# A change to a kernel

A Trainium2 kernel in Tile. Each change is traced through the code before it is run; then its result is given, and at the end why.

## The inputs

From the reference program:

~~~python
kernel_name = 'mk_gnn_preln_d1_gnn_r8_c1a144'
def setup_inputs(seed: int=0):
    np.random.seed(seed)
    _w = jnp.asarray
    def _rec_inputs():
        import jax
        import jax.numpy as jnp
        _gk = jax.random.key(seed)
        x = -0.0005121 + 1.001 * jax.random.normal(jax.random.fold_in(_gk, 1), (12500, 64), jnp.float32)
        _s = jax.random.randint(jax.random.fold_in(_gk, 2), (200000,), 0, 12500, jnp.int32)
        _d = jax.random.randint(jax.random.fold_in(_gk, 3), (200000,), 0, 12500, jnp.int32)
        _loop = jnp.arange(12500, dtype=jnp.int32)
        src = jnp.concatenate([_s, _d, _loop])
        dst = jnp.concatenate([_d, _s, _loop])
        _o = jnp.argsort(dst, stable=True)
        src = src[_o]
        dst = dst[_o]
        edge_attr_32 = -9.77346e-05 + 0.999888 * jax.random.normal(jax.random.fold_in(_gk, 12), (412500, 32), jnp.float32)
        return (x, src, dst, edge_attr_32)
    x, src, dst, edge_attr_32 = _rec_inputs()
    def _L0_gnn_setup():
        import jax, jax.numpy as jnp
        import numpy as np
        N_NODES = 6250
        N_EDGES = 200000
        NODE_DIM = 64
        EDGE_DIM = 32
        UNITS = 64
        def _glorot(key, shape):
            fan_in, fan_out = (shape[0], shape[1])
            lim = jnp.sqrt(6.0 / (fan_in + fan_out))
            return jax.random.uniform(key, shape, jnp.float32, -lim, lim)
        key = jax.random.key(seed)
        ks = jax.random.split(key, 16)
        msg_in = 2 * NODE_DIM + EDGE_DIM
        upd_in = NODE_DIM + UNITS
        return {'node_features': jax.random.normal(ks[0], (N_NODES, NODE_DIM), jnp.float32), 'edge_features': jax.random.normal(ks[1], (N_EDGES, EDGE_DIM), jnp.float32), 'senders': jax.random.randint(ks[2], (N_EDGES,), 0, N_NODES, jnp.int32), 'receivers': jnp.sort(jax.random.randint(ks[3], (N_EDGES,), 0, N_NODES, jnp.int32)), 'W1': _glorot(ks[4], (msg_in, UNITS)), 'b1': jnp.zeros((UNITS,), jnp.float32), 'W2': _glorot(ks[5], (UNITS, UNITS)), 'b2': jnp.zeros((UNITS,), jnp.float32), 'Wa1': _glorot(ks[6], (msg_in, UNITS)), 'ba1': jnp.zeros((UNITS,), jnp.float32), 'Wa2': _glorot(ks[7], (UNITS, 1)), 'ba2': jnp.zeros((1,), jnp.float32), 'Wu1': _glorot(ks[8], (upd_in, UNITS)), 'bu1': jnp.zeros((UNITS,), jnp.float32), 'Wu2': _glorot(ks[9], (UNITS, UNITS)), 'bu2': jnp.zeros((UNITS,), jnp.float32)}
    _L0_gnn_all = _L0_gnn_setup()
    _L0_gnn_in = {k: v for k, v in _L0_gnn_all.items() if k in ('W1', 'b1', 'W2', 'b2', 'Wa1', 'ba1', 'Wa2', 'ba2', 'Wu1', 'bu1', 'Wu2', 'bu2')}
    del _L0_gnn_all
    return {'x': x, 'src': src, 'dst': dst, 'edge_attr_32': edge_attr_32, 'L0_gnn_W1': _L0_gnn_in['W1'], 'L0_gnn_b1': _L0_gnn_in['b1'], 'L0_gnn_W2': _L0_gnn_in['W2'], 'L0_gnn_b2': _L0_gnn_in['b2'], 'L0_gnn_Wa1': _L0_gnn_in['Wa1'], 'L0_gnn_ba1': _L0_gnn_in['ba1'], 'L0_gnn_Wa2': _L0_gnn_in['Wa2'], 'L0_gnn_ba2': _L0_gnn_in['ba2'], 'L0_gnn_Wu1': _L0_gnn_in['Wu1'], 'L0_gnn_bu1': _L0_gnn_in['bu1'], 'L0_gnn_Wu2': _L0_gnn_in['Wu2'], 'L0_gnn_bu2': _L0_gnn_in['bu2']}
~~~

## The kernel

This version passes the check below. Parts that the changes do not touch are left out, as marked.

~~~python
from contextlib import ExitStack
import concourse.bass as bass
import concourse.tile as tile
from concourse import bass_isa, mybir
from concourse._compat import with_exitstack
from concourse.masks import make_identity
F32 = mybir.dt.float32
I32 = mybir.dt.int32
AF = mybir.ActivationFunctionType
ALU = mybir.AluOpType
AX = mybir.AxisListType
ENG = mybir.EngineType
PSUM = bass.MemoryType.PSUM
DRAM = bass.MemoryType.DRAM
P = 128
EP = 128
D = 64
DE = 32
U = 64
C = 2 * U
S1 = U + 1
K = 8
G = 16
R = 32
SHIFT = 8
W = R + SHIFT
WR = 64
H = K // 2
E2 = H * EP
B = 4
ACTS = 6
WINS = 3
NQ = 4
NC = 8
TABLES = 4
RAW = 4
STEP = 24
WARM = 3
ROUND = 12582912.0
WIDE = 128
EPS = 1e-5
NEG = -3.0e38
BIG = 3.0e38
PARTS = [("pair", 4 * C), ("we", C), ("bias", C), ("wu2h", 2 * D), ("wa2", U), ("bu2", D), ("w2b", U), ("wu1a", U), ("wu2", D), ("ba2", 1), ("w_bup", 2 * U), ("bu1", 1)]
HALVED = 3
WHY = "a receiver's number; windows past the last node are padded"
@with_exitstack
def gnn_kernel(ctx: ExitStack, tc: tile.TileContext, n_edges, x, src, dst, dst_row, first, edge,
               weights, out):
    nc = tc.nc
    NB = x.shape[0] // P
    T = src.shape[1]
    NG = T // K
    NP = NB * P
    CB = 14 if NB % 14 == 0 else 2
    full = n_edges // EP
    const = ctx.enter_context(tc.tile_pool(name="const", bufs=1))
    dram = ctx.enter_context(tc.tile_pool(name="dram", bufs=1, space=DRAM))
    ts_d = dram.tile([NP, C], F32, name="ts_d")
    tr_d = dram.tile([NP + WR, C], F32, name="tr_d")
    bu_d = dram.tile([U, NB, P], F32, name="bu_d")
    NT = -(-NB // NC)
    bq_d = dram.tile([NT, P, P // 2 * NC], F32, name="bq_d")
    xb_d = dram.tile([NT, P, NC * D], F32, name="xb_d")
    ident = const.tile([P, P], F32, name="ident")
    make_identity(nc, ident)
    w_all = const.tile([P, sum(n for _, n in PARTS)], F32, name="w_all")
    part, at = {}, 0
# ... lines 69 to 78 left out
    src_full = const.tile([P, T], I32, name="src_sb")
    src_sb = src_full[:EP]
    base_sb = const.tile([1, NG + 1], I32, name="base_sb")
    iota_w = const.tile([P, 2, W], F32, name="iota_w")
    nc.gpsimd.iota(iota_w, pattern=[[-SHIFT, 2], [1, W]], base=0, channel_multiplier=0,
                   allow_small_or_imprecise_dtypes=True)
    iota_p = const.tile([P, 1], F32, name="iota_p")
# ... lines 86 to 88 left out
    real = const.tile([EP, K], F32, name="real")
# ... lines 90 to 92 left out
    unreal = const.tile([EP, K], F32, name="unreal")
    nc.vector.tensor_scalar(unreal, real, 1.0, BIG, op0=ALU.subtract, op1=ALU.mult)
    zero = const.tile([P, P], F32, name="zero")
    nc.vector.memset(zero, 0.0)
    ones = const.tile([P, P], F32, name="ones")
    nc.vector.memset(ones, 1.0)
    starts = list(range(0, NG - 11, B)) + [NG - 11, NG - 9] + list(range(NG - 7, NG))
    NS = len(starts)
    nmax = const.tile([P, NS + 1], F32, name="nmax")
    nc.vector.memset(nmax[:, 0:1], BIG)
    total = const.tile([P, 1], F32, name="total")
    nc.vector.memset(total, 0.0)
    start = const.tile([P, 2], F32, name="start")
    nc.vector.memset(start[:, 0:1], 0.0)
    nc.vector.memset(start[:, 1:2], BIG)
    bases = const.tile([33, NG + 1], I32, name="bases")
    nc.vector.memset(bases[0:1, NG:], 0)
    nc.vector.memset(bases[32:33, NG:], 0)
    acts = [const.tile([EP, K, S1], F32, name=f"acts{i}") for i in range(ACTS)]
    for a in acts:
        nc.vector.memset(a[:, :, U:S1], 1.0)
    wins = [const.tile([P, 2, 2, C], F32, name=f"wins{i}") for i in range(WINS)]
    for w in wins:
        nc.vector.memset(w, 0.0)
    stack = const.tile([2 * D, C], F32, name="stack")
    w2t = const.tile([U, S1], F32, name="w2t")
    w2u = const.tile([S1, 2, U], F32, name="w2u")
    dloc = const.tile([EP, T], F32, name="dloc")
    bj = const.tile([P, NG, 2], F32, name="bj")
    hT = const.tile([2 * D, NB // 2, P], F32, name="hT")
    far = const.tile([EP, 3], F32, name="far")
    wrong = const.tile([EP, 1], I32, name="wrong")
    gather = ctx.enter_context(tc.tile_pool(name="gather", bufs=6))
    with tc.tile_pool(name="node1", bufs=1) as node1, \
            tc.tile_pool(name="node", bufs=2) as node, \
            tc.tile_pool(name="node_ps", bufs=2, space=PSUM) as node_ps:
        x_v = x.rearrange("(p b) d -> p b d", b=NB)
        nc.sync.dma_start(src_full[:, :RAW * K], src[:, :RAW * K])
        raws = [gather.tile([P, K, C], F32, name="gs").rearrange("p k c -> p (k c)").rearrange(
# ... lines 132 to 140 left out
        for c, n in chunks:
            xc = node.tile([P, CB, D], F32, name="xc", bufs=min(len(chunks), 8))[:, :n, :]
# ... lines 143 to 149 left out
        dst_full = node1.tile([P, T], I32, name="dst_sb")
        nc.sync.dma_start(dst_full, dst)
        dst_sb = dst_full[:EP]
        base_full = node1.tile([P, NG], I32, name="base_p")
# ... lines 154 to 156 left out
        pin = tc.keep_in_program_order
        def windows():
# ... lines 159 to 166 left out
            pin(nc.vector.tensor_scalar(bases[32:33, :NG], base_sb[:, :NG], float(W - NP // 2), 0.0,
                                        op0=ALU.add, op1=ALU.max))
            for h in range(2):
                pin(nc.vector.tensor_scalar(bj[:, :, h], base_full, iota_p, float(SHIFT * h),
                                            op0=ALU.add, op1=ALU.add))
            fall = node1.tile([EP, NG - 1], F32, name="fall")
            pin(nc.vector.tensor_tensor(fall, base_p[:, :NG - 1], base_p[:, 1:], ALU.subtract))
            pin(nc.vector.tensor_reduce(far[:, 2:3], fall, AX.X, ALU.max))
        eps = node1.tile([P, 1], F32, name="eps")
        nc.vector.memset(eps, EPS)
        pin(nc.scalar.activation(node1.tile([P, 1], F32, name="spare"), eps, AF.Sqrt))
        xms, sqs, rstds, hs, tss = ({} for _ in range(5))
        def squares(i):
            subtract(i)
            square(i)
        def subtract(i):
            n = chunks[i][1]
            total = node.tile([P, CB], F32, name="total")[:, :n]
            pin(nc.vector.tensor_reduce(total, xcs[i], AX.X, ALU.add))
            xm = xms[i] = xcs[i]
            pin(nc.vector.scalar_tensor_tensor(xm, total[:, :, None].to_broadcast([P, n, D]), -1.0 / D,
                                               xcs[i], op0=ALU.mult, op1=ALU.add))
        def square(i):
            n = chunks[i][1]
            sq = sqs[i] = node.tile([P, CB, D], F32, name="sq", bufs=3)[:, :n, :]
            pin(nc.scalar.activation(sq, xms[i], AF.Square))
        def totals(i):
            n = chunks[i][1]
            rstd = rstds[i] = node.tile([P, CB], F32, name="rstd")[:, :n]
            pin(nc.vector.tensor_reduce(rstd, sqs.pop(i), AX.X, ALU.add))
        def deviation(i):
            pin(nc.scalar.activation(rstds[i], rstds[i], AF.Sqrt, bias=eps, scale=1.0 / D))
        def normal(i):
            n = chunks[i][1]
            rstd = rstds.pop(i)
            pin(nc.vector.reciprocal(rstd, rstd))
            h = hs[i] = node.tile([P, CB, D], F32, name="h")[:, :n, :]
            pin(nc.vector.scalar_tensor_tensor(h, xms.pop(i), 0.0,
                                               rstd[:, :, None].to_broadcast([P, n, D]),
                                               op0=ALU.max, op1=ALU.mult))
        def transpose(i):
            c, nn = chunks[i]
            h = hs.pop(i)
            pts = []
            for b in range(0, nn, 8):
                n = min(8, nn - b)
                pt = node_ps.tile([P, 4, P], F32, name="pt")
                for k in range(n // 2):
                    pin(nc.tensor.transpose(pt[:, k, :], h[:, b + 2 * k:b + 2 * k + 2, :], ident))
                q = (c + b) // 2
                pin(nc.scalar.copy(hT[:, q:q + n // 2, :], pt[:, :n // 2, :]))
        def rows_of(pn, r, c, m):
            for k in range(m // 2):
                for h in range(2):
                    rows = slice(h * D, (h + 1) * D)
                    pin(nc.tensor.matmul(pn[:, h, k, :], hT[rows, c // 2 + k, :],
                                         w_pair[rows, r, h * C:(h + 1) * C], start=True, stop=True))
        def senders(i, first, last):
            c, nn = chunks[i]
            last = min(last, nn)
            if first == 0:
                tss[i] = node.tile([P, CB, C], F32, name="ts")[:, :nn, :]
            ts = tss[i]
            for b in range(first, last, 8):
                m = min(8, last - b)
                pn = node_ps.tile([P, 2, 4, C], F32, name="pn", bufs=3)
                rows_of(pn, 0, c + b, m)
                pin(nc.scalar.copy(ts[:, b:b + m, :].rearrange("p (k h) c -> p h k c", h=2), pn[:, :, :m // 2, :]))
            if last == nn:
                pin(nc.sync.dma_start(
                    ts_d.rearrange("(p b) f -> p b f", b=NB)[:, c:c + nn, :], tss.pop(i)))
        def products():
            w2t_ps = node_ps.tile([P, 4, P], F32, name="pt")[:U, 0, :S1]
            pin(nc.tensor.transpose(w2t_ps, w2b, ident[:S1, :S1]))
            pin(nc.scalar.copy(w2t, w2t_ps))
            w2u_ps = node_ps.tile([P, 4, P], F32, name="pt")[:S1, 0, :U]
            pin(nc.tensor.matmul(w2u_ps, w2t, wu1a, start=True, stop=True))
            pin(nc.scalar.copy(w2u, w2u_ps[:, None, :].to_broadcast([S1, 2, U])))
            for w in wins:
                for r in range(2):
                    rows = slice(WR + r * DE, WR + (r + 1) * DE)
                    pin(nc.scalar.copy(w[rows, :, r, :], we[rows, None, :].to_broadcast([DE, 2, C])))
        RD = 2 * K
        raw_sum, raw_dev = ([node1.tile([P, RD], F32, name=f"{k}{a}") for a in range(RAW // 2)]
# ... lines 251 to 253 left out
        def raw_center(a):
            pin(nc.vector.tensor_reduce(raw_sum[a], flats[a], AX.X, ALU.add))
            pin(nc.vector.scalar_tensor_tensor(flats[a], raw_sum[a][:, :, None].to_broadcast([P, RD, D]), -1.0 / D,
                                               flats[a], op0=ALU.mult, op1=ALU.add))
            sq = raw_sq[a] = node_ps.tile([P, 2, 4, C], F32, name="pn", bufs=3).rearrange(
                "p h k c -> p (h k c)").rearrange("p (r d) -> p r d", d=D)
            pin(nc.scalar.activation(sq, flats[a], AF.Square))
        def raw_total(a):
            pin(nc.vector.tensor_reduce(raw_dev[a], raw_sq.pop(a), AX.X, ALU.add))
            pin(nc.scalar.activation(raw_dev[a], raw_dev[a], AF.Sqrt, bias=eps, scale=1.0 / D))
        def raw_normal(a):
            pin(nc.vector.reciprocal(raw_dev[a], raw_dev[a]))
            pin(nc.vector.scalar_tensor_tensor(flats[a], flats[a], 0.0, raw_dev[a][:, :, None].to_broadcast([P, RD, D]),
                                               op0=ALU.max, op1=ALU.mult))
        def raw_turn(a):
            for r in range(2):
                pt = node_ps.tile([P, 4, P], F32, name="pt")
                for k in range(4):
                    pin(nc.tensor.transpose(pt[:, k, :], raws[a][:, r, 2 * k:2 * k + 2, :], ident))
                pin(nc.scalar.copy(raws[a][:, r, :, :], pt))
# ... lines 274 to 278 left out
        for i in range(nch + 1):
# ... lines 280 to 285 left out
            if i < nch:
                deviation(i)
            if i >= 2 and chunks[i - 2][1] > 8:
                senders(i - 2, 8, CB)
            if i + 2 < nch:
# ... lines 291 to 304 left out
        for c, nn in chunks:
            if c in raw_work:
                raw_work[c]()
            tr = node.tile([P, CB, C], F32, name="tr")[:, :nn, :]
            for b in range(0, nn, 8):
                n = min(8, nn - b)
                pn = node_ps.tile([P, 2, 4, C], F32, name="pn", bufs=3)
# ... lines 312 to 323 left out
def tile_bias(tc, c, first, v, work, ps, bus):
    nc = tc.nc
    pin = tc.keep_in_program_order
    m = min(NC, v["NB"] - c)
    if first:
        bus[c] = work.tile([U, P * NC], F32, name="bu", bufs=1)[:, :P * m]
    elif m <= 4:
        return
    i = 0 if first else 4
    n = min(4, m - i)
    pb = ps.tile([P, 4, P], F32, name="mt")[:, :n // 2, :]
    pin(nc.tensor.matmul(pb, v["w_bup"], v["hT"][:, (c + i) // 2:(c + i + n) // 2, :], start=True, stop=True))
    to = bus[c].rearrange("u (h p b) -> u h p b", h=2, b=m)
    for b in range(i, i + n):
        r = b % 2
        if b >= i + 2 and m // 2 > 1:
            continue
        q = 2 if m // 2 > 1 else 1
        rows = slice(r * U, (r + 1) * U)
        pin(nc.vector.tensor_scalar(
            to[:, :, :, b:b + 2 * q - 1:2],
            pb[rows, (b - i) // 2:(b - i) // 2 + q, :].rearrange("u q (h p) -> u h p q", h=2),
            v["bu1"][rows], None, op0=ALU.add))
def tile_bias_out(tc, c, v, bus):
    m = min(NC, v["NB"] - c)
    for h in range(2):
        tc.nc.sync.dma_start(v["bq_d"][c // NC, h * U:(h + 1) * U, :P // 2 * m],
                             bus[c][:, h * P // 2 * m:(h + 1) * P // 2 * m])
def halves(ap, c, n, h, NB):
    return ap.rearrange("(h p b) d -> h p b d", h=2, b=NB)[h, :, c:c + n, :].rearrange("p (k i) d -> p k (i d)", k=2)
def tile_rest(tc, c, step, v, work, rest):
    nc = tc.nc
    n = min(NC, v["NB"] - c)
    if step == 0:
        xt = rest[c] = work.tile([P, 4 * P], F32, name="xt", bufs=1)[:, :n * D]
        for h in range(2):
            nc.sync.dma_start(xt[:, h * n // 2 * D:(h + 1) * n // 2 * D], halves(v["x"], c, n, h, v["NB"]))
    elif step == 1:
        xv = rest[c].rearrange("p (b d) -> p b d", d=D)
        tc.keep_in_program_order(
            nc.vector.tensor_tensor(xv, xv, v["bu2_r"][:, None, :].to_broadcast([P, n, D]), ALU.add))
    else:
        nc.sync.dma_start(v["xb_d"][c // NC, :, :n * D], rest.pop(c))
def one_pass(tc, n_edges, v):
    nc = tc.nc
    NB, T, NG, NP, NT = (v[k] for k in ("NB", "T", "NG", "NP", "NT"))
# ... lines 370 to 376 left out
    AHEAD = 2
    starts, NS, nmax, total, start, ones, bases, acts, wins, stack, w2u = (
        v[k] for k in ("starts", "NS", "nmax", "total", "start", "ones", "bases", "acts", "wins",
                       "stack", "w2u"))
    batch = [sum(1 for i in starts if i <= g) - 1 for g in range(NG)]
    size = [e - i for i, e in zip(starts, starts[1:] + [NG])]
    pin = tc.keep_in_program_order
    with ExitStack() as ctx:
        keep = ctx.enter_context(tc.tile_pool(name="keep", bufs=1))
        NH = NP // 2
        sums = keep.tile([P, NH + 2 * W], F32, name="sums")
        stand = keep.tile([P, NH + 2 * W], F32, name="stand")
        base_lo, base_hi = bases[0:1], bases[32:33]
        scale = keep.tile([P, NS], F32, name="scale")
        inv = keep.tile([P, 1], F32, name="inv")
        eos = [keep.tile([P, NQ * H * P], F32, name=f"eo{i}") for i in range(2)]
        dbs = keep.tile([P, NQ * H * P], F32, name="dbs")
        hT = v["hT"].rearrange("d b p -> d (b p)")
        with tc.tile_pool(name="work2", bufs=2) as work2, \
                tc.tile_pool(name="small", bufs=3) as small, \
                tc.tile_pool(name="pre_ps", bufs=AHEAD + 1, space=PSUM) as pre_ps, \
                tc.tile_pool(name="one_ps", bufs=1, space=PSUM) as one_ps:
            pes, gss, lgs, ps_, psums, sps, pps, ees, mts, sms = ({} for _ in range(10))
            at_sp, at_lo, at_hi, bus, rest = {}, {}, {}, {}, {}
            tr_w = bass.AP(tensor=tr_d.tensor, offset=tr_d.offset,
                           ap=[[C, NP + WR - SHIFT], [SHIFT * C, 2], [1, C]])
            def registers(g, engine, at, base=base_sb, top=NP - 1):
                n = min(NQ, NG + (base is not base_sb) - g)
                _, regs = nc.values_load_multi_w_load_instructions(
                    base[0:1, g:g + n], engines=[engine], min_val=0, max_val=top,
                    skip_runtime_bounds_check_because=WHY)
                for i in range(n):
                    at[g + i] = regs[i]
            def load(g):
                t = g * K
                if g % NQ == 0:
                    registers(g, ENG.SP, at_sp)
                full = None if g < RAW else gather.tile([P, K, C], F32, name="gs")
                gss[g] = full
                for j in range(0 if g < RAW else K):
                    rows = WIDE if j == 3 else EP
                    nc.gpsimd.indirect_dma_start(
                        out=full[:rows, j, :], out_offset=None, in_=ts_d[:, :],
                        in_offset=bass.IndirectOffsetOnAxis(ap=src_full[:rows, t + j:t + j + 1], axis=0))
                if g % NQ == 0:
                    n = min(NQ, NG - g) * E2
                    eo = eos[g // NQ % 2]
                    i = g // NQ % 2
                    db = dbs[i * WR:(i + 1) * WR].bitcast(I32)
                    for i in range(g, min(g + NQ, NG)):
                        e = slice((i - g) * E2, (i - g + 1) * E2)
                        ees[i] = eo[:, e], db[:, e]
                    nc.sync.dma_start(eo[WR:, :n],
                                      edge[:, g * E2:g * E2 + n])
                    for r in range(2):
                        nc.sync.dma_start(
                            db[r * R:(r + 1) * R, :n],
                            bass.AP(tensor=dst_row.tensor, offset=dst_row[r:r + 1, g * E2:].offset,
                                    ap=[[0, R], [1, n]]))
                eo, db = ees.pop(g)
                win = wins[g % WINS]
                for r in range(2):
                    nc.sync.dma_start(win[r * R:(r + 1) * R, :, r, :],
                                      tr_w[bass.ds(at_sp[g], R), :, :])
                for h in range(2):
                    e = slice(h * E2 // 2, (h + 1) * E2 // 2)
                    pin(nc.vector.tensor_scalar(eo[:WR, e], db[:, e], bj[g // NQ % 2 * WR:(g // NQ % 2 + 1) * WR, g, h:h + 1], None,
                                                op0=ALU.is_equal))
                pe = pes[g] = pre_ps.tile([P, K, C], F32, name="pe")[:EP]
                for q in range(H):
                    pin(nc.tensor.matmul(pe[:, 2 * q:2 * q + 2, :], eo[:, q * EP:(q + 1) * EP],
                                         win[:, q // 2, :, :], start=True,
                                         stop=g >= RAW))
                    if g < RAW:
                        turned = v["raws"][g // 2][:, g % 2].rearrange("p k d -> p (k d)")
                        pin(nc.tensor.matmul(pe[:, 2 * q:2 * q + 2, :], turned[:, q * EP:(q + 1) * EP],
                                             v["w_pair"][:, 0], start=False, stop=True))
            def begin(g):
                gs = gss.pop(g)
                sm = sms[g] = work2.tile([EP, K, C], F32, name="sm", bufs=2)
                if g < RAW:
                    pin(nc.vector.tensor_copy(sm, pes[g]))
                else:
                    pin(nc.vector.tensor_tensor(sm, pes[g], gs, ALU.add))
                pin(nc.scalar.activation(pes[g], sm, AF.Tanh))
            def end(g, then=None):
                s = batch[g]
                if g == starts[s]:
                    lgs[s] = small.tile([EP, B * K], F32, name="lg")
                gs, th = sms.pop(g), pes.pop(g)
                def message():
                    pin(nc.vector.scalar_tensor_tensor(acts[g % ACTS][:, :, 0:U], th[:, :, U:C], 1.0,
                                                       gs[:, :, U:C], op0=ALU.add, op1=ALU.mult))
                if g < NG - 1:
                    message()
                att = th[:, :, 0:U]
                pin(nc.vector.scalar_tensor_tensor(att, th[:, :, 0:U], 1.0, gs[:, :, 0:U],
                                                   op0=ALU.add, op1=ALU.mult))
                pin(nc.vector.tensor_tensor(att, att, wa2[:EP, None, :].to_broadcast([EP, K, U]),
                                            ALU.mult))
                k = (g - starts[s]) * K
                pin(nc.vector.tensor_reduce(lgs[s][:, k:k + K], att, AX.X, ALU.add))
                if then:
                    then()
                if g == starts[s] + size[s] - 1:
                    mts[s] = top(s)
                if g == NG - 1:
                    message()
            def top(s):
                n = size[s] * K
                lg = lgs[s]
                pin(nc.vector.tensor_tensor(lg[:, :n], lg[:, :n], ba2_c[:EP].to_broadcast([EP, n]), ALU.add))
                if s == NS - 1:
                    pin(nc.vector.tensor_tensor(lg[:, n - K:n], lg[:, n - K:n], real, ALU.mult))
                    pin(nc.vector.tensor_tensor(lg[:, n - K:n], lg[:, n - K:n], unreal, ALU.add))
                mx = small.tile([EP, 1], F32, name="mx")
                pin(nc.vector.tensor_reduce(mx, lg[:, :n], AX.X, ALU.max))
                mt = one_ps.tile([P, 4, P], F32, name="mt")[:, 0, :EP]
                pin(nc.tensor.transpose(mt, mx.to_broadcast([EP, P]), ident[:EP, :EP]))
                return mt
            def weigh(s):
                n = size[s] * K
                gm = small.tile([P, 1], F32, name="gm")
                pin(nc.vector.tensor_reduce(gm, mts.pop(s), AX.X, ALU.max, negate=True))
                pin(nc.vector.tensor_tensor(nmax[:, s + 1:s + 2], gm, nmax[:, s:s + 1], ALU.min))
                fall = small.tile([P, 1], F32, name="fall")
                pin(nc.vector.tensor_tensor(fall, nmax[:, s + 1:s + 2], nmax[:, s:s + 1], ALU.subtract))
                pin(nc.scalar.activation(scale[:, s:s + 1], fall, AF.Exp))
                p = ps_[s] = small.tile([EP, B * K], F32, name="p")
                psum = small.tile([EP, 1], F32, name="psum")
                pin(nc.scalar.activation(p[:, :n], lgs.pop(s)[:, :n], AF.Exp, bias=nmax[:EP, s + 1:s + 2],
                                         accum_out=psum))
                psums[s] = psum
            bank = one_ps.tile([P, 4, P], F32, name="sp").rearrange("p k c -> p (k c)")
# ... lines 511 to 513 left out
            def by_node(g):
                k = (g - starts[batch[g]]) * K
                wt = work2.tile([EP, K, W], F32, name="wt")
                p = ps_[batch[g]]
                pin(nc.vector.tensor_tensor(
                    same.rearrange("p (r h) w -> p r h w", r=2), iota_ps[:, :, None, :].to_broadcast([EP, 2, H, W]),
                    dloc[:, g * K:(g + 1) * K].rearrange("p (r h) -> p r h", r=2)[:, :, :, None].to_broadcast(
                        [EP, 2, H, W]), ALU.is_equal))
                pin(nc.vector.tensor_tensor(wt, same, p[:, k:k + K, None].to_broadcast([EP, K, W]), ALU.mult))
                sp = sps[g] = bank[:S1, :W]
                for j in range(K):
                    pin(nc.tensor.matmul(sp, acts[g % ACTS][:, j, :], wt[:, j, :],
                                         start=j == 0, stop=j == K - 1))
            def out_of(g):
                sp = sps[g]
                ss = sps[g] = work2.tile([S1, W], F32, name="ss")
                pin(nc.vector.tensor_copy(ss, sp))
            def project(g):
                pp = pps[g] = one_ps.tile([P, 4, P], F32, name="mt")[:, 0, :W]
                pin(nc.tensor.matmul(pp, w2u.rearrange("s h u -> s (h u)"), sps.pop(g),
                                     start=True, stop=True))
            def put(g, part=None):
                if g % NQ == 0 and g not in at_lo:
                    registers(g, ENG.DVE, at_lo, base_lo, NH + W)
                    registers(g, ENG.DVE, at_hi, base_hi, NH + W)
                s = batch[g]
                for h, at in enumerate((at_lo, at_hi)):
                    rows, cols = slice(h * U, (h + 1) * U), bass.ds(at[g], W)
                    if part != "stand":
                        pp = pps[g]
                        if g == starts[s]:
                            pin(nc.vector.scalar_tensor_tensor(sums[rows, cols], sums[rows, cols],
                                                               scale[rows, s:s + 1], pp[rows],
                                                               op0=ALU.mult, op1=ALU.add))
                        else:
                            pin(nc.vector.tensor_tensor(sums[rows, cols], sums[rows, cols], pp[rows],
                                                        ALU.add))
                    if part != "sums":
                        pin(nc.vector.tensor_copy(stand[rows, cols],
                                                  nmax[rows, s + 1:s + 2].to_broadcast([U, W])))
            assert NB % 2 == 0 and NT <= 13
            bs, xs, spare = {}, {}, {}
            def width(t):
                return min(NC, NB - t * NC)
            def inputs(t):
                n = P // 2 * NC
                if t < 8:
                    i = (t // 4 + (NG - 1) // NQ + 1) % 2
                    bs[t], xs[t] = eos[i][:, t % 4 * n:(t % 4 + 1) * n], hT[:, t * n:(t + 1) * n]
                else:
                    gs = gather.tile([P, K, C], F32, name="gs").rearrange("p k c -> p (k c)")
                    bs[t], xs[t] = gs[:, :n], gs[:, n:]
                m = width(t)
                bs[t], xs[t] = bs[t][:, :P // 2 * m], xs[t][:, :m * D]
                nc.sync.dma_start(bs[t], bq_d[t, :, :P // 2 * m])
                nc.sync.dma_start(xs[t], xb_d[t, :, :m * D])
            at, weighed = [None, None], [0]
            def weigh_upto(s):
                while weighed[0] <= s:
                    weigh(weighed[0])
                    weighed[0] += 1
            def totals(s):
                pin(nc.vector.scalar_tensor_tensor(total[:EP], total[:EP], scale[:EP, s:s + 1], psums.pop(s),
                                                   op0=ALU.mult, op1=ALU.add))
            def sum_up(g):
                one, two = at
                if one is not None:
                    out_of(one)
                yield
                if two is not None:
                    put(two)
                yield
                if one is not None:
                    project(one)
                if g is not None:
                    s = batch[g]
                    weigh_upto(s)
                    if g == starts[s]:
                        totals(s)
                    by_node(g)
                at[:] = g, one
                yield
            for g in range(AHEAD):
                load(g)
            done = 0
            for g in range(NG):
                more = None
                if done <= g - B - 1 or g >= NG - 14 and done < g - 3 or g >= NG - 8 and done < g - 2 or \
                        g >= NG - 6 and done < g - 1 or g >= NG - 4 and done < g:
                    more, done = sum_up(done), done + 1
                if more and g == NG - 1:
                    next(more)
                begin(g)
                if more and g < NG - 1:
                    next(more)
                if g < 4:
                    w = -(-(NH + 2 * W) // 4)
                    for k, table in enumerate((sums, stand)):
                        piece = table[:, g * w:min((g + 1) * w, NH + 2 * W)]
                        pin(nc.scalar.activation(
                            piece, start[:, k:k + 1].to_broadcast([P, piece.shape[1]]), AF.Copy))
                if more:
                    next(more)
                if g + AHEAD < NG:
                    load(g + AHEAD)
                t, r = divmod(g - 16, STEP)
                if 0 <= t < NT and r in (1, 5):
                    tile_bias(tc, t * NC, r == 1, v, work2, one_ps, bus)
                if more:
                    next(more)
                if g == NG - 1:
                    break
                end(g)
                if batch[g] and g == starts[batch[g]]:
                    weigh_upto(batch[g] - 1)
                if g in (NG - 15, NG - 9, NG - 7, NG - 5):
                    for _ in sum_up(done):
                        pass
                    done += 1
                    if g == starts[batch[g]] + size[batch[g]] - 1:
                        weigh_upto(batch[g])
                for t in {NG - 5: [0, 1], NG - 4: [2, 3], NG - 2: range(4, NT)}.get(g, []):
                    inputs(t)
                if g == min(30, NG):
                    pin(nc.vector.tensor_reduce(far[:, 0:1], dloc, AX.X, ALU.max))
                    pin(nc.vector.tensor_scalar(far[:, 0:1], far[:, 0:1], -float(R - 1), None,
                                                op0=ALU.add))
                if g == min(40, NG):
                    pin(nc.vector.tensor_reduce(far[:, 1:2], dloc, AX.X, ALU.min, negate=True))
                if g == min(46, NG):
                    worst = small.tile([EP, 1], F32, name="worst", bufs=1)
                    pin(nc.vector.tensor_reduce(worst, far, AX.X, ALU.max))
                    worst_ps = one_ps.tile([P, 4, P], F32, name="mt")[:EP, 0, :EP]
                    pin(nc.tensor.transpose(worst_ps, worst.to_broadcast([EP, EP]), ident[:EP, :EP]))
                if g == min(47, NG):
                    pin(nc.vector.tensor_reduce(worst, worst_ps, AX.X, ALU.max))
                    pin(nc.vector.tensor_scalar(wrong, worst, 0.0, None, op0=ALU.is_gt))
                if 0 <= t < NT:
                    if r == 7:
                        tile_bias_out(tc, t * NC, v, bus)
                    elif r in (0, 3, 6):
                        tile_rest(tc, t * NC, r // 3, v, work2, rest)
            tc.mark_branch_hint_location("again", "LikelyTaken",
                                         engines=[ENG.SP, ENG.DVE, ENG.PE, ENG.Activation])
            def factors():
                fac = stand[:, W:W + NH]
                pin(nc.scalar.activation(fac, fac, AF.Exp, bias=last, scale=-1.0))
            two, one = at[1], at[0]
            end(NG - 1, then=lambda: put(two))
            out_of(one)
            weigh_upto(NS - 1)
            totals(NS - 1)
            project(one)
            put(one, "stand")
            put(NG - 1, "stand")
            last = nmax[:, NS:NS + 1]
            factors()
            by_node(NG - 1)
            put(one, "sums")
            free = [work2.tile([P, K, C], F32, name="sm", bufs=2).rearrange("p k c -> p (k c)") for _ in range(2)]
            free.append(hT[:, 8 * P // 2 * NC:8 * P // 2 * NC + K * C])
            uts, outs = ([f[:, i * P // 2 * NC:(i + 1) * P // 2 * NC] for f in free] for i in range(2))
            free_ps = [pre_ps.tile([P, K, C], F32, name="pe").rearrange("p k c -> p (k c)") for _ in range(3)]
            sv, fv = (t[:, W:W + NH].rearrange("f (p b) -> f p b", b=NB) for t in (sums, stand))
            pos = {}
            def first(t):
                n = width(t)
                ut, at = uts[t % 3][:, :P // 2 * n], slice(t * NC, t * NC + n)
                pin(nc.vector.scalar_tensor_tensor(ut.rearrange("u (p b) -> u p b", b=n), sv[:, :, at], inv,
                                                   fv[:, :, at], op0=ALU.mult, op1=ALU.mult))
                pin(nc.gpsimd.tensor_tensor(ut, ut, bs.pop(t), ALU.add))
            def silu(t):
                ut = uts[t % 3][:, :P // 2 * width(t)]
                pin(nc.scalar.activation(ut, ut, AF.Silu))
            def second(t):
                n = width(t) // 2
                uv = uts[t % 3][:, :P * n].rearrange("u (m i) -> u i m", i=n)
                po = pos[t] = free_ps[t % 3][:, :H * 2 * D].rearrange("p (i h d) -> p i h d", h=2, d=D)[:, :n]
                for i in range(n):
                    pin(nc.tensor.matmul(po[:, i, :, :], uv[:, i], wu2h, start=True, stop=True))
            def rest(t):
                n = width(t)
                res = outs[t % 3][:, :n * D]
                rv, xv = (a.rearrange("p (h i d) -> p i h d", h=2, d=D) for a in (res, xs.pop(t)))
                pin(nc.vector.tensor_tensor(rv, pos.pop(t), xv, ALU.add))
                for h in range(2):
                    nc.sync.dma_start(halves(v["out"], t * NC, n, h, NB), res[:, h * n // 2 * D:(h + 1) * n // 2 * D])
            all_ps = one_ps.tile([P, 4, P], F32, name="mt")[:, 0, :]
            pin(nc.tensor.matmul(all_ps[:, 0:1], ones, total, start=True, stop=True))
# ... lines 703 to 707 left out
            put(NG - 1, "sums")
            for t in range(NT + 2):
                if t < NT:
                    first(t)
                if 1 <= t <= NT:
                    silu(t - 1)
                    second(t - 1)
# ... lines 715 to 718 left out
def general(tc, n_edges, v, dst):
    nc = tc.nc
    NB, T, NG, NP, CB, full = (v[k] for k in ("NB", "T", "NG", "NP", "CB", "full"))
# ... lines 722 to 725 left out
    with ExitStack() as ctx:
        keep = ctx.enter_context(tc.tile_pool(name="keep_g", bufs=1))
        act_d = dram.tile([EP, T, S1], F32, name="act_d")
        sum_d = [dram.tile([NP + P, S1], F32, name=f"sum_d{r}") for r in range(TABLES)]
        before = keep.tile([EP, EP], F32, name="before")
        nc.vector.memset(before, 1.0)
        nc.gpsimd.affine_select(before, before, pattern=[[-1, EP]], compare_op=ALU.is_gt, fill=0.0,
                                base=0, channel_multiplier=1)
        spare = keep.tile([EP, 1], F32, name="spare")
        nc.gpsimd.iota(spare, pattern=[[0, 1]], base=NP, channel_multiplier=1,
                       allow_small_or_imprecise_dtypes=True)
        dst_sb = keep.tile([EP, T], I32, name="dst_g")
        nc.sync.dma_start(dst_sb, dst)
        dstf = keep.tile([EP, T], F32, name="dstf")
        nc.vector.tensor_copy(dstf, dst_sb)
        logit = keep.tile([EP, T], F32, name="logit")
        zero = keep.tile([P, 9 * S1], F32, name="zero_g")
# ... lines 743 to 749 left out
        with tc.tile_pool(name="bu_g", bufs=2) as work:
            for t in range(v["NT"]):
                m = min(NC, NB - t * NC)
                raw = work.tile([U, 2, P // 2 * NC], F32, name="raw_g")
                for h in range(2):
                    nc.sync.dma_start(raw[:, h, :P // 2 * m], v["bq_d"][t, h * U:(h + 1) * U, :P // 2 * m])
                bu = work.tile([U, NC, P], F32, name="bu_g")[:, :m, :]
                for h in range(2):
                    nc.scalar.copy(bu[:, :, h * P // 2:(h + 1) * P // 2],
                                   raw[:, h, :P // 2 * m].rearrange("u (p b) -> u b p", b=m))
                nc.sync.dma_start(bu_d[:, t * NC:t * NC + m, :], bu)
        with tc.tile_pool(name="gather_g", bufs=2) as gather, \
                tc.tile_pool(name="edge_g", bufs=2) as work, \
                tc.tile_pool(name="edge_g_ps", bufs=2, space=PSUM) as edge_ps:
            for g in range(0, T, G):
                ng = min(G, T - g)
                et = work.tile([DE, 2, G // 2 * EP], F32, name="et")
# ... lines 767 to 769 left out
                act = work.tile([EP, G, S1], F32, name="act")
                nc.vector.memset(act[:, :, U:S1], 1.0)
                for k in range(0, ng, K):
                    gs = gather.tile([EP, K, C], F32, name="gs_g")
                    gd = gather.tile([EP, K, C], F32, name="gd_g")
                    for j in range(K):
                        t = g + k + j
                        for to, table, idx in ((gs, ts_d, src_sb), (gd, tr_d, dst_sb)):
                            nc.gpsimd.indirect_dma_start(
                                out=to[:, j, :], out_offset=None, in_=table[:, :],
                                in_offset=bass.IndirectOffsetOnAxis(ap=idx[:, t:t + 1], axis=0))
                    pe = edge_ps.tile([P, K, C], F32, name="pe_g")[:EP]
                    for j in range(K):
                        nc.tensor.matmul(pe[:, j, :], et[:, j % 2, (k + j) // 2 * EP:((k + j) // 2 + 1) * EP],
                                         w_edge[:DE],
                                         start=True, stop=True)
                    nc.vector.tensor_tensor(gs, gs, gd, ALU.add)
                    nc.vector.tensor_tensor(gs, pe, gs, ALU.add)
                    nc.scalar.activation(act[:, k:k + K, 0:U], gs[:, :, U:C], AF.Silu, scale=2.0)
                    att = work.tile([EP, K, U], F32, name="att_g")
                    nc.scalar.activation(att, gs[:, :, 0:U], AF.Silu, scale=2.0)
                    nc.vector.tensor_tensor(att, att, wa2[:EP, None, :].to_broadcast([EP, K, U]), ALU.mult)
                    nc.vector.tensor_reduce(logit[:, g + k:g + k + K], att, AX.X, ALU.add)
# ... lines 793 to 798 left out
        top = keep.tile([P, 1], F32, name="top")
        nc.vector.memset(top, NEG)
        nc.vector.tensor_reduce(top[:EP], logit, AX.X, ALU.max)
        top_all = keep.tile([P, 1], F32, name="top_all")
        nc.gpsimd.partition_all_reduce(top_all, top, P, bass_isa.ReduceOp.max)
        nc.vector.tensor_scalar(top_all, top_all, -1.0, None, op0=ALU.mult)
        nc.scalar.activation(logit, logit, AF.Exp, bias=top_all[:EP])
        total = keep.tile([P, 1], F32, name="total_g")
        nc.vector.memset(total, 0.0)
        nc.vector.tensor_reduce(total[:EP], logit, AX.X, ALU.add)
        inv = keep.tile([P, 1], F32, name="inv_g")
        nc.gpsimd.partition_all_reduce(inv, total, P, bass_isa.ReduceOp.add)
        nc.vector.reciprocal(inv, inv)
        with tc.tile_pool(name="sums_g", bufs=2) as work, \
                tc.tile_pool(name="sums_g_ps", bufs=2, space=PSUM) as sums_ps:
            for g in range(0, T, G):
                ng = min(G, T - g)
                act = work.tile([EP, G, S1], F32, name="act")
                nc.sync.dma_start(act[:, :ng, :], act_d[:, g:g + ng, :])
                for k in range(0, ng, K):
                    t = g + k
                    mine = dstf[:, t:t + K]
                    row = sums_ps.tile([P, K, P], F32, name="row")[:EP, :, :EP]
# ... lines 822 to 824 left out
                    same = work.tile([EP, K, EP], F32, name="same")
                    nc.vector.tensor_tensor(same, row, mine[:, :, None].to_broadcast([EP, K, EP]), ALU.is_equal)
                    weight = work.tile([EP, K, EP], F32, name="weight")
# ... lines 828 to 830 left out
                    later = work.tile([EP, K], F32, name="later")
                    nc.vector.tensor_reduce(later, same, AX.X, ALU.max)
                    away = work.tile([EP, K], F32, name="away")
                    nc.vector.tensor_scalar(away, mine, -1.0, spare, op0=ALU.mult, op1=ALU.add)
                    nc.vector.tensor_tensor(away, away, later, ALU.mult)
                    to = work.tile([EP, K], I32, name="to")
                    nc.vector.tensor_tensor(to, away, mine, ALU.add)
                    ps = sums_ps.tile([P, K, P], F32, name="ps_g")[:EP]
# ... lines 839 to 841 left out
                    sm = work.tile([EP, K, S1], F32, name="sm")
                    nc.scalar.copy(sm, ps[:, :, :S1])
                    for j in range(K):
                        nc.gpsimd.indirect_dma_start(
                            out=sum_d[(t + j) % TABLES][:, :],
                            out_offset=bass.IndirectOffsetOnAxis(ap=to[:, j:j + 1], axis=0),
                            in_=sm[:, j, :], in_offset=None, compute_op=ALU.add)
        x_v = v["x"].rearrange("(p b) d -> p b d", b=NB)
        out_v = v["out"].rearrange("(p b) d -> p b d", b=NB)
        sum_v = [s[:NP, :].rearrange("(p b) f -> p b f", b=NB) for s in sum_d]
        with tc.tile_pool(name="upd_g", bufs=2) as work, \
                tc.tile_pool(name="upd_g_ps", bufs=2, space=PSUM) as upd_ps:
            for c in range(0, NB, CB):
                part = work.tile([P, TABLES, CB, S1], F32, name="part")
# ... lines 856 to 859 left out
                xc = work.tile([P, CB, D], F32, name="xc_g")
                nc.sync.dma_start(xc, x_v[:, c:c + CB, :])
                res = work.tile([P, CB, D], F32, name="res_g")
                for b in range(0, CB, 4):
                    n = min(4, CB - b)
                    pa = upd_ps.tile([S1, 4, P], F32, name="pa")
                    for i in range(n):
                        nc.tensor.transpose(pa[:, i, :], part[:, 0, b + i, :], ident)
                    sT = work.tile([S1, 4, P], F32, name="sT")
                    nc.vector.tensor_copy(sT[:, :n, :], pa[:, :n, :])
                    pg = upd_ps.tile([U, 4, P], F32, name="pg")
                    nc.tensor.matmul(pg[:, :n, :], w2b, sT[:, :n, :], start=True, stop=True)
                    aT = work.tile([U, 4, P], F32, name="aT")
                    nc.vector.tensor_scalar(aT[:, :n, :], pg[:, :n, :], inv[:U], None, op0=ALU.mult)
                    pu = upd_ps.tile([U, 4, P], F32, name="pu_g")
                    nc.tensor.matmul(pu[:, :n, :], wu1a, aT[:, :n, :], start=True, stop=True)
                    uT = work.tile([U, 4, P], F32, name="uT_g")
                    bb = work.tile([U, 4, P], F32, name="bb_g")
# ... lines 878 to 880 left out
                    po = upd_ps.tile([P, 4, D], F32, name="po_g")
# ... lines 882 to 887 left out
_WEIGHTS = ["W1", "b1", "W2", "b2", "Wa1", "ba1", "Wa2", "ba2", "Wu1", "bu1", "Wu2", "bu2"]
def _laid_out(w):
    import numpy as np
    first = np.concatenate([w["Wa1"], w["W1"]], axis=1)
    part = {k: np.zeros((P, n), np.float32) for k, n in PARTS}
    for r in range(2):
        for h in range(2):
            at = (2 * r + h) * C
            part["pair"][h * D:(h + 1) * D, at:at + C] = first[r * D:(r + 1) * D]
    for r in (0, 64, 96):
        part["we"][r:r + DE] = first[2 * D:]
    part["bias"][:] = np.concatenate([w["ba1"], w["b1"]])
    for h in range(2):
        part["wu2h"][h * U:(h + 1) * U, h * D:(h + 1) * D] = w["Wu2"]
    part["wa2"][:] = w["Wa2"].reshape(-1)
    part["bu2"][:] = w["bu2"]
    part["ba2"][:] = w["ba2"]
    for r in range(2):
        part["w_bup"][r * D:(r + 1) * D, r * U:(r + 1) * U] = w["Wu1"][:D]
    part["bu1"][:, 0] = np.tile(w["bu1"], 2)
    part["w2b"][:S1] = np.concatenate([w["W2"], w["b2"][None]])
    part["wu1a"][:U] = w["Wu1"][D:]
    part["wu2"][:U] = w["Wu2"]
    return np.concatenate([part[k] for k, _ in PARTS], axis=1)
def kernel(x, src, dst, edge_attr_32, **weights):
    import numpy as np
    import concourse.bacc as bacc
    from concourse.bass_utils import run_bass_kernel_spmd
    x, src, dst, edge = (np.asarray(a) for a in (x, src, dst, edge_attr_32))
    n, e = x.shape[0], src.shape[0]
    nb = -(-n // P)
    t = -(-e // (EP * K)) * K
    def padded(a, rows, mode="constant"):
        return np.pad(a, [(0, rows - a.shape[0])] + [(0, 0)] * (a.ndim - 1), mode=mode)
    dst_row = padded(dst, t * EP, "edge")
    arrays = {
        "x": padded(x, nb * P),
        "src": padded(np.ascontiguousarray(padded(src, t * EP).reshape(t, EP).T), P),
        "dst": padded(np.ascontiguousarray(dst_row.reshape(t, EP).T), P),
        "dst_row": np.ascontiguousarray(dst_row.reshape(t // 2, 2, EP).transpose(1, 0, 2).reshape(2, -1)),
        "first": np.ascontiguousarray(dst_row[None, ::EP * K]),
        "edge": np.ascontiguousarray(
            padded(edge, t * EP).reshape(t // 2, 2, EP, DE).transpose(1, 3, 0, 2).reshape(2 * DE, -1)),
    }
    arrays["weights"] = _laid_out({w: np.asarray(weights[f"L0_gnn_{w}"]) for w in _WEIGHTS})
    arrays = {f"in_{k}_dram": v for k, v in arrays.items()}
    nc = bacc.Bacc("TRN2", target_bir_lowering=False, num_devices=1)
    args = [nc.dram_tensor(k, v.shape, mybir.dt.from_np(v.dtype), kind="ExternalInput").ap()
            for k, v in arrays.items()]
    out = nc.dram_tensor("out_0_dram", (nb * P, D), F32, kind="ExternalOutput").ap()
    with tile.TileContext(nc) as tc:
        gnn_kernel(tc, e, *args, out)
    r = run_bass_kernel_spmd(nc, [arrays], core_ids=[0])
    return r.results[0]["out_0_dram"][:n]
~~~

## The check

Each version is built for the chip and then run in the instruction-level simulator with its race detector on. The run must end, and the outputs must be finite and agree with the reference within bounds. A version can fail by a data race, a semaphore race, a deadlock, NaN or inf, wrong values, a read of memory that it has not written, or a refusal by the build. The simulator fills memory that was never written with NaN and refuses most reads of bytes that still belong to an earlier tile. Tile gives a tile its slot at its first write; tiles of one tag take their slots in the order in which the code first writes them, while other ready work may be reordered; a deadlock over slots is found when the kernel is built.

## Change 1, to the kernel above

~~~diff
--- before.py
+++ after.py
@@ -37,6 +37,7 @@
 STEP = 24
 WARM = 3
 ROUND = 12582912.0
+RING = 8192
 WIDE = 128
 EPS = 1e-5
 NEG = -3.0e38
@@ -397,6 +398,7 @@
                 tc.tile_pool(name="pre_ps", bufs=AHEAD + 1, space=PSUM) as pre_ps, \
                 tc.tile_pool(name="one_ps", bufs=1, space=PSUM) as one_ps:
             pes, gss, lgs, ps_, psums, sps, pps, ees, mts, sms = ({} for _ in range(10))
+            ths = {}
             at_sp, at_lo, at_hi, bus, rest = {}, {}, {}, {}, {}
             tr_w = bass.AP(tensor=tr_d.tensor, offset=tr_d.offset,
                            ap=[[C, NP + WR - SHIFT], [SHIFT * C, 2], [1, C]])
@@ -453,17 +455,19 @@
                                              v["w_pair"][:, 0], start=False, stop=True))
             def begin(g):
                 gs = gss.pop(g)
-                sm = sms[g] = work2.tile([EP, K, C], F32, name="sm", bufs=2)
+                sm = sms[g] = work2.tile([EP, K, C], F32, name="sm", bufs=3)
                 if g < RAW:
                     pin(nc.vector.tensor_copy(sm, pes[g]))
                 else:
                     pin(nc.vector.tensor_tensor(sm, pes[g], gs, ALU.add))
-                pin(nc.scalar.activation(pes[g], sm, AF.Tanh))
+                th = ths[g] = work2.tile([EP, K, C], F32, name="th", bufs=2)
+                pin(nc.scalar.activation(th, sm, AF.Tanh))
             def end(g, then=None):
                 s = batch[g]
                 if g == starts[s]:
                     lgs[s] = small.tile([EP, B * K], F32, name="lg")
-                gs, th = sms.pop(g), pes.pop(g)
+                gs, th = sms.pop(g), ths.pop(g)
+                pes.pop(g)
                 def message():
                     pin(nc.vector.scalar_tensor_tensor(acts[g % ACTS][:, :, 0:U], th[:, :, U:C], 1.0,
                                                        gs[:, :, U:C], op0=ALU.add, op1=ALU.mult))
@@ -598,8 +602,8 @@
             done = 0
             for g in range(NG):
                 more = None
-                if done <= g - B - 1 or g >= NG - 14 and done < g - 3 or g >= NG - 8 and done < g - 2 or \
-                        g >= NG - 6 and done < g - 1 or g >= NG - 4 and done < g:
+                if done <= g - B - 2 or g >= NG - 13 and done < g - 4 or g >= NG - 7 and done < g - 3 or \
+                        g >= NG - 5 and done < g - 2 or g >= NG - 3 and done < g - 1 or g == NG - 1:
                     more, done = sum_up(done), done + 1
                 if more and g == NG - 1:
                     next(more)
@@ -617,21 +621,24 @@
                 if g + AHEAD < NG:
                     load(g + AHEAD)
                 t, r = divmod(g - 16, STEP)
-                if 0 <= t < NT and r in (1, 5):
-                    tile_bias(tc, t * NC, r == 1, v, work2, one_ps, bus)
+                if 0 <= t < NT and r in (2, 6):
+                    tile_bias(tc, t * NC, r == 2, v, work2, one_ps, bus)
                 if more:
                     next(more)
                 if g == NG - 1:
                     break
-                end(g)
-                if batch[g] and g == starts[batch[g]]:
-                    weigh_upto(batch[g] - 1)
-                if g in (NG - 15, NG - 9, NG - 7, NG - 5):
+                for e in range(max(g - 1, 0), g):
+                    end(e)
+                    if batch[e] and e == starts[batch[e]]:
+                        weigh_upto(batch[e] - 1)
+                if g in (NG - 14, NG - 8, NG - 6, NG - 4, NG - 2):
                     for _ in sum_up(done):
                         pass
                     done += 1
-                    if g == starts[batch[g]] + size[batch[g]] - 1:
-                        weigh_upto(batch[g])
+                    if g == NG - 2:
+                        end(g)
+                    elif g == starts[batch[g - 1]] + size[batch[g - 1]]:
+                        weigh_upto(batch[g - 1])
                 for t in {NG - 5: [0, 1], NG - 4: [2, 3], NG - 2: range(4, NT)}.get(g, []):
                     inputs(t)
                 if g == min(30, NG):
@@ -670,7 +677,7 @@
             factors()
             by_node(NG - 1)
             put(one, "sums")
-            free = [work2.tile([P, K, C], F32, name="sm", bufs=2).rearrange("p k c -> p (k c)") for _ in range(2)]
+            free = [work2.tile([P, K, C], F32, name="sm", bufs=3).rearrange("p k c -> p (k c)") for _ in range(2)]
             free.append(hT[:, 8 * P // 2 * NC:8 * P // 2 * NC + K * C])
             uts, outs = ([f[:, i * P // 2 * NC:(i + 1) * P // 2 * NC] for f in free] for i in range(2))
             free_ps = [pre_ps.tile([P, K, C], F32, name="pe").rearrange("p k c -> p (k c)") for _ in range(3)]
@@ -931,7 +938,8 @@
     }
     arrays["weights"] = _laid_out({w: np.asarray(weights[f"L0_gnn_{w}"]) for w in _WEIGHTS})
     arrays = {f"in_{k}_dram": v for k, v in arrays.items()}
-    nc = bacc.Bacc("TRN2", target_bir_lowering=False, num_devices=1)
+    nc = bacc.Bacc("TRN2", target_bir_lowering=False, num_devices=1,
+                   dynamic_dma_scratch_size=RING)
     args = [nc.dram_tensor(k, v.shape, mybir.dt.from_np(v.dtype), kind="ExternalInput").ap()
             for k, v in arrays.items()]
     out = nc.dram_tensor("out_0_dram", (nb * P, D), F32, kind="ExternalOutput").ap()
~~~

### Trace

**Step 1, the hunks.**
- `RING = 8192` is passed as `dynamic_dma_scratch_size`. It touches the SBUF carveout.
- `ths = {}` is a new Python dict.
- `begin`: tag `sm` goes from 2 to 3 bufs. Tanh now writes a new SBUF tag `th` (2 bufs) instead of `pes[g]`.
- `end`: reads `ths.pop(g)` and drops `pes`.
- Main loop: `sum_up` lags by 6 instead of 5, with new tail thresholds.
- `tile_bias` moves to r = 2, 6.
- `end(g-1)` replaces `end(g)`. The extra `sum_up` calls move to NG-14, -8, -6, -4, -2, and `end(NG-2)` follows the last.
- `free` uses `sm` with bufs=3.

**Step 2, sizes.** 412500 edges over 1024 give T = 3224 and NG = 403. NB = 98, NP = 12544, NH = 6272, NT = 13. `starts` is 0,4,...,388, then 392, 394, 396..402, so NS = 107 (batches 97 = 388..391, 98 = 392..393, 99 = 394..395, 100..106 single).

**Step 3, does SBUF hold?** Growth is one `sm` slot (4096) and two `th` slots (8192), 12288 in all. If the carveout falls from 16384 to 8192, the limit is 229376 - 8192 = 221184 bytes.
- const: w_all 5384, src 12896, dloc 12896, bj 3224, hT 25088, acts 12480, wins 6144, ident/zero/ones 1536, stack 512, iota_w 320, base_sb and bases 3232, nmax 432, w2t and w2u 772. Sum 84916.
- gather: 6 x 4096 = 24576.
- keep: sums and stand 50816, eos 16384, dbs 8192, scale and inv 432. Sum 75824.
- work2: sm 12288, th 8192, bu 4096, xt 2048, wt 2560, ss 320. Sum 29504.
- small: about 850. `same`, declared in left-out lines, is probably 1280.

The total is about 216950, leaving about 4200 bytes for padding and left-out constants. Printed leftovers such as `real`, `unreal`, `iota_p` and `far` are at most tens of bytes each. The old code had 8300 spare, so the margin halves but stays positive. It fits by the printed lines.

**Step 4, is the smaller ring enough?** Each gather moves 128 rows. By the Trainium skill's DMA page, a 128-partition transfer gives about nine descriptors of 16 bytes per engine and side. Even if both sides shared one partition's 8192 bytes, many gathers would fit, and no single gather nears it. The skill does not state a minimum ring. No fault is visible.

**Step 5, `th` and `sm` lifetimes.** Trip 0: begin(0), `range(0, 0)` is empty. Trip 1: begin(1), end(0). Trip 2: begin(2) first writes th(2) in th(0)'s slot, whose last use is end(0) in trip 1. Live `th` before each end is two, bufs 2. Live `sm` is also two, bufs 3. th is fully written by Tanh over [EP,K,C] before `th[:, :, U:C]` and the in-place `att`. All operands start at partition 0 in SBUF, legal for DVE and ScalarE. Closed.

**Step 6, are all groups ended once?** Trips 1..401 end 0..400. Trip 401 also runs `end(g)` for 401. Trip 402 breaks, and `end(NG - 1, then=...)` does 402. Closed.

**Step 7, PSUM.** `pe` is 4096 bytes, two banks, three bufs: six banks. `mt` and `sp` take one each, making eight. pe(g) is now freed by the `sm` add, earlier than before. load(g+2) reuses pe(g-1), read in trip g-1. Closed.

**Step 8, steady `sum_up`.** Trip 6 runs sum_up(0). In general trip g runs sum_up(g-6). For batch b, end(4b+3) in trip 4b+4 makes `mts[b]`. Trip 4b+5 runs end(4b+4), then `weigh_upto(b)`. Trip 4b+6 runs by_node(4b). Acts: end(g-1) in trip g overwrites `acts[(g-1)%6]`, last read by by_node(g-7) in trip g-1. No live message is lost. At most two `p` tiles live against bufs 3.

**Step 9, can the single `mt` slot deadlock?** Trip 4b+4: project(4b-3), by_node(4b-2), top(b). The top transpose waits for put(4b-3), which DVE does in trip 4b+5. Before it on DVE come out_of(4b-2), fed by matmuls ahead of top(b) on PE, and begin(4b+5), fed by load in trip 4b+3. Then project(4b-2) waits for weigh(b), on DVE after by_node(4b-1)'s products and end(4b+4). These need wt(4b-3)'s slot and acts of 4b-2, both released by PE work ahead of top(b). No cycle.

**Step 10, `tile_bias`.** r = 2 and 6 give trips 18, 22, 42, 46, all 2 mod 4, when no `top` tile is outstanding. put has already run that trip, so its slot is free. `tile_bias_out` at r = 7 follows r = 6. For trip 46, `worst_ps` comes after project(39) and waits for put(39) in trip 47. Project(40) then waits for the `worst` reduce after end(46), which does not need it. Closed.

**Step 11, the tail.**
- Trip 389: sum_up(383), end(388), weigh(96), sum_up(384); done 385.
- Trips 390..394: sum_up(385..389). Trip 393 weighs 97, made in trip 392; its project(387) waits for that reduce, whose DVE predecessors only need earlier PE work.
- Trip 395: sum_up(390), end(394), weigh(98), sum_up(391). Trip 396: sum_up(392), end(395) makes top(99).
- Trip 397: sum_up(393), then end(396) writes top(100) before weigh(99) in code. Slot order is top(99), project(392), top(100), project(393). DVE order is weigh(99), out_of(393), put(392), by_node(394), weigh(100). out_of(393) needs matmuls ahead of top(100) on PE; weigh(100) needs top(100), freed by put(392). The `elif` is true (396+1), so weigh(100) comes. No cycle.
- Trip 398: sum_up(395), end(397). Trip 399: sum_up(396), end(398), weigh(101), sum_up(397), weigh(102), the same pattern.
- Trip 400: sum_up(398), end(399). Trip 401: sum_up(399) weighs 103, end(400), sum_up(400) weighs 104, end(401) makes top(105).
- Trip 402: sum_up(401) weighs 105; three `next` calls run its three parts. `at` is (401, 400).

Every `mts[s]` exists before its `pop`.

**Step 12, the epilogue.** It needs at = (401, 400), batch 106 unweighed and totals through 105. All hold. put(400) inside `then` frees `mt` before top(106). `free` takes two `sm` slots after end(402), and `free_ps` three `pe` slots with readers done.

**Step 13, inputs.** inputs(0) in trip 398 uses eos[(0+100+1)%2] = eos[1], last used by group 399, loaded in trip 397. The trips of `inputs` did not move. Closed.

**Step 14, left-out lines.** The declaration of `same` and parts of the raw work are unseen; the diff touches neither.

**Step 15, weighing.** No fault follows from any printed line. The riskiest new access is the `mt` write of top(100) in trip 397, closed by `weigh_upto(batch[g - 1])` and put(392) inside sum_up(394). Residual risk is the roughly 4 KB SBUF margin and the halved ring. The forecast is a pass.

Verdict before the run: it passes the check (chance of passing: 85 in 100).

### Result

The version passed the check. It also gave the right result on a Trainium2 chip.

## Why change 1 passed

A near version deadlocked:

~~~text
DeadlockException: Deadlock detected!
Tile mt_30134 (needed by I-30135, InstMatmult from kernel.py::499) is waiting for a slot of tag 'mt' (without tag= or offset=, a tile's tag is its name) of pool 'one_ps' (bufs=1); all of that tag's slots are held by mt_30103.
If the tiles on a line above must be live at the same time, raise bufs= for their tag or give some of them another tag.
  line 948, in kernel: with tile.TileContext(nc) as tc:
~~~

From that version to this one:

~~~diff
--- before.py
+++ after.py
@@ -632,14 +632,12 @@
                     if batch[e] and e == starts[batch[e]]:
                         weigh_upto(batch[e] - 1)
-                if g == NG - 2:
-                    weigh_upto(batch[g] - 1)
-                    end(g)
                 if g in (NG - 14, NG - 8, NG - 6, NG - 4, NG - 2):
                     for _ in sum_up(done):
                         pass
                     done += 1
-                    e = g - (g < NG - 2)
-                    if e == starts[batch[e]] + size[batch[e]] - 1:
-                        weigh_upto(batch[e])
+                    if g == NG - 2:
+                        end(g)
+                    elif g == starts[batch[g - 1]] + size[batch[g - 1]]:
+                        weigh_upto(batch[g - 1])
                 for t in {NG - 5: [0, 1], NG - 4: [2, 3], NG - 2: range(4, NT)}.get(g, []):
                     inputs(t)
~~~

The risk is the single `mt` slot of `one_ps` (bufs=1), shared by `project`, `top` and `tile_bias`, and also by `worst_ps` and `all_ps`. In trip 401 (g = NG - 2), `sum_up(399)` issues project(398). Its slot is freed only by `put(398)`, which belongs to the next `sum_up`. Then `end(400)` issues the transpose of top(104).

In the passing version `sum_up(400)` follows. DVE reaches `out_of(399)` and `put(398)` before `weigh_upto(s)` reads top(104), so the transpose gets its slot. `end(g)` and top(105) come after that. Project(399) takes the slot before top(105), and `put(399)` in trip 402 frees it before weigh(105).

The near version had `weigh_upto(batch[g] - 1)` and `end(g)` ahead of that `sum_up`. On in-order DVE, weigh(104) then waits for top(104), which waits for the slot of project(398), whose reader `put(398)` stands behind weigh(104). Counting lines puts kernel.py::499 at the transpose in `top`. So mt_30134 is likely top(104) and mt_30103 likely project(398); the message names neither.

The message gives the slot rule. The cycle comes from the order of `pin` calls in the code.

The trace in hindsight. The forecast was right. Steps 9 and 11 decided it, by following `mt` between `project`, `top`, `weigh` and `put`. Recounts agree: NG = 403, NS = 107, 216950 bytes by the printed lines together with the guessed 1280 for `same`, and the tail's `sum_up` and `weigh` numbers. The weak place is trip 401: step 11 lists its calls but does not walk its slots, and step 15 names trip 397 as riskiest, while the near version broke in trip 401, the only trip in which its lines act differently. The build and run settle that space and the scratch size sufficed here; the allowance for `same` in step 3 was a guess at a left-out line. The separately reported chip run gave the right result, for this version only.

To carry over. When a change moves calls that share a one-slot PSUM tag in a pinned software pipeline, walk the slot's holders through every tail trip, and check that the reader freeing each holder is not queued behind a read of the tile waiting for that slot.
